# A change to a kernel

A Trainium2 kernel in raw Bass. Each change is traced through the code before it is run; then its result is given, and at the end why.

## The inputs

From the reference program:

~~~python
kernel_name = 'mk_adaln_attn_ffn_d1_seqx_r4_4112a3'
~~~

The reference program's inputs, by name, type and shape:

~~~text
x: float32 [8, 256, 512]
cond_2048: float32 [8, 512]
L0_cond_Wq: float32 [256, 256]
L0_cond_Wk: float32 [256, 256]
L0_cond_Wv: float32 [256, 256]
L0_cond_b: float32 [1]
L0_attn_Wq: float32 [512, 512]
L0_attn_Wk: float32 [512, 512]
L0_attn_Wv: float32 [512, 512]
L0_attn_Wo: float32 [512, 512]
L0_cond2_W_ih: float32 [512, 1536]
L0_cond2_W_hh: float32 [512, 1536]
L0_cond2_b_ih: float32 [1536]
L0_cond2_b_hh: float32 [1536]
L0_ffn_gate_w: float32 [8, 512]
L0_ffn_gate_b: float32 [8]
L0_ffn_bias: float32 [8]
L0_ffn_w1: float32 [8, 352, 512]
L0_ffn_b1: float32 [8, 352]
L0_ffn_w2: float32 [8, 512, 352]
L0_ffn_b2: float32 [8, 512]
~~~

## The kernel

This version passes the check below. Parts that the changes do not touch are left out, as marked.

~~~python
from contextlib import ExitStack
import concourse.bass as bass
from concourse import mybir
F32 = mybir.dt.float32
F16 = mybir.dt.float16
BF16 = mybir.dt.bfloat16
I32 = mybir.dt.int32
ALU = mybir.AluOpType
ACT = mybir.ActivationFunctionType
AX = mybir.AxisListType
P = 128
B, S, D = 8, 256, 512
KD = D // P
# ... lines 14 to 22 left out
NQ = G3 // P
NE, HF = 8, 352
TOK = B * S
FC = (HF + P - 1) // P
HL = HF - (FC - 1) * P
SPT = 32
TT = SPT * B
NT = S // SPT
HFP = FC * P
EH = NE // 2
C_ID = 0
C_DESC8 = C_ID + P
C_ALL = C_DESC8 + NE
# ... lines 36 to 46 left out
def program(nc, ins, out):
    ctx = ExitStack()
    with ctx:
        def sb(stack, name, shape, dt=F32):
            return stack.enter_context(nc.sbuf_tensor(name, shape, dt))
        def sem(stack, name):
            return stack.enter_context(nc.semaphore(name))
        ps = ctx.enter_context(nc.psum_tensor("ps", [P, 8, 512], F32))
        cst = sb(ctx, "cst", [P, C_ALL])
        x1T = sb(ctx, "x1T", [P, KD, S, B])
        ident = cst[:, C_ID:C_ID + P]
        att = ExitStack()
        with att:
            hT = sb(att, "hT", [P, KD, B, S])
            first_attention_uniform_and_general(nc, ins, ps, cst, ident, x1T, hT, sb, sem)
            second_attention(nc, ins, ps, cst, ident, x1T, hT, sb, sem)
        gru_and_ffn(nc, ins, out, ps, cst, ident, x1T, sb, sem)
def first_attention_uniform_and_general(nc, ins, ps, cst, ident, x1T, hT, sb, sem):
    st = ExitStack()
    with st:
# ... lines 67 to 71 left out
        top = sb(st, "top", [B, 1])
# ... lines 73 to 102 left out
        with nc.Block() as block:
            @block.sync
            def _(sp):
                sp.dma_start(mask[:, :], ins["cond"]).then_inc(d_mask, 16)
                sp.dma_start(b0[:, :], ins["cond_b"]).then_inc(d_mask, 16)
                sp.dma_start(cst[:, :], ins["consts"]).then_inc(d_cst, 16)
# ... lines 109 to 113 left out
                sp.dma_start(wv[:, :, :], ins["cond_WvT"].rearrange("(k p) o -> p k o", p=P)).then_inc(d_wv, 16)
                sp.dma_start(x1T[:, :, :, :].rearrange("p k s b -> p k (s b)"),
                             ins["xT"].rearrange("(k p) n -> p k n", p=P)).then_inc(d_xT, 16)
# ... lines 117 to 122 left out
            def _(dve):
                n = [0]
                def step(ins_):
                    n[0] += 1
                    ins_.then_inc(v_step, 1)
                    dve.wait_ge(v_step, n[0])
# ... lines 129 to 140 left out
                nc.vector.scalar_tensor_tensor(out=bias[:, :], in0=mask[:, :], scalar=bz[:, 0:1],
                                               in1=pen[:, :], op0=ALU.mult, op1=ALU.add).then_inc(v_rows, 1)
# ... lines 143 to 158 left out
            def _(pe):
# ... lines 160 to 166 left out
                for b in range(B):
                    bank = b % 4
# ... lines 169 to 309 left out
def second_attention(nc, ins, ps, cst, ident, x1T, hT, sb, sem):
    st = ExitStack()
    with st:
# ... lines 313 to 323 left out
        tmp = sb(st, "tmp", [P, KD, S])
# ... lines 325 to 355 left out
        v_d = sem(st, "v_d")
# ... lines 357 to 368 left out
        with nc.Block() as block:
            @block.sync
            def _(sp):
                sp.dma_start(tab[:, :], ins["table"]).then_inc(d_tab, 16)
                for t, name in ((wq, "attn_WqT"), (wk, "attn_WkT"), (wv, "attn_WvT"), (wo, "attn_WoT")):
                    sp.dma_start(t[:, :, :], ins[name].rearrange("(k p) o -> p k o", p=P)).then_inc(d_w, 16)
# ... lines 375 to 381 left out
            def _(pe):
# ... lines 383 to 387 left out
                def scores(b, r, h):
                    n = b * (2 * NH) + r * NH + h
                    bank = h % 4
# ... lines 391 to 412 left out
                with pe.Fori(0, B) as b:
# ... lines 414 to 436 left out
                    for h in range(NH + 1):
                        if h < NH:
                            scores(b, 0, h)
                        if h >= 1:
                            g = h - 1
                            pe.wait_ge(v_d, b * NH + g + 1)
# ... lines 443 to 452 left out
                    for h in range(NH + 2):
# ... lines 454 to 456 left out
                        if 0 <= g < NH:
# ... lines 458 to 464 left out
                            bank = 4 + g % 2
# ... lines 466 to 492 left out
            def _(act):
                def exps(b, r, h):
# ... lines 495 to 506 left out
                    bank = h % 4
# ... lines 508 to 547 left out
            def _(dve):
# ... lines 549 to 558 left out
                def maxima(b, r, h):
                    n = b * (2 * NH) + r * NH + h
                    dve.wait_ge(p_s, n + 2)
                    bank = h % 4
# ... lines 563 to 570 left out
                with dve.Fori(0, B) as b:
# ... lines 572 to 586 left out
                    for h in range(NH + 1):
                        if h < NH:
                            maxima(b, 0, h)
                        if h >= 1:
                            g = h - 1
                            recip(b, 0, g)
                            nc.vector.tensor_copy(rdiag[:, g, :, g], rl[:, 0, g, :]).then_inc(v_d, 1)
                    dve.wait_ge(p_c, (b + 1) * NH)
                    c = [0]
                    def step(i_):
                        c[0] += 1
                        i_.then_inc(v_k, 1)
                        dve.drain()
# ... lines 600 to 639 left out
                            nc.vector.tensor_scalar(En[:, g % 2, P:P + S], E[:, g % 2, P:P + S], rl[:, 1, g, 1:2],
                                                    None, ALU.mult).then_inc(v_n, 1)
                    for m in range(KD):
                        dve.wait_ge(p_o, b * KD + m + 1)
                        xv = x1T[:, m, :, bass.ds(b, 1)].rearrange("p s a -> p (s a)")
                        nc.vector.tensor_tensor(xv, ps[:, m, 0:S], xv, ALU.add).then_inc(v_x, 1)
K_STEPS = 2 + 2 * (HEAVY // 8) + 5 * (HEAVY % 8)
# ... lines 647 to 653 stand in the diff
DOWN_AT = [[max(REST_AT[i] + 1, DOWN_FIRST + (2 * i + half) * (DOWN_LAST - DOWN_FIRST + 1) // (2 * NCH))
            for half in range(2)] for i in range(NCH)]
BCAST_AT = [GATE_AT[e * FC] - 2 for e in range(NE)]
B2_AT = 5
TB = max(sum(ACT_AT[j] <= REST_AT[i] for j in range(i, NCH)) for i in range(NCH))
RING = max(sum(CAST_AT[j] <= DOWN_AT[i][1] for j in range(i, NCH)) for i in range(NCH))
assert all(UP_AT[i] > ACT_AT[i - 2] - 1 for i in range(2, NCH))
assert all(CAST_AT[i] > DOWN_AT[i - RING][1] for i in range(RING, NCH))
assert all(ACT_AT[i] > REST_AT[i - TB] for i in range(TB, NCH))
assert all(BCAST_AT[e] > BCAST_AT[e - 1] + 1 for e in range(1, NE)) and BCAST_AT[0] >= 4
assert all(BCAST_AT[e] + 1 > GATE_AT[(e - 1) * FC - 1] for e in range(2, NE))
assert DOWN_AT[NCH - 1][1] < SPT - 2
R_STEPS = 17
def gru_and_ffn(nc, ins, out, ps, cst, ident, x1T, sb, sem):
    top = ExitStack()
    with top:
        whf = sb(top, "whf", [P, KD, G3])
        w1f = sb(top, "w1f", [P, KD, 2, EH * HFP])
        w2f = sb(top, "w2f", [P, FC, 2, EH * D])
        gi = sb(top, "gi", [P, NQ, SPT, B])
        h32 = sb(top, "h32", [P, KD, B])
        hp = sb(top, "hp", [P, KD, 2, B], F16)
        gwp = sb(top, "gwp", [P, KD, 2, NE], F16)
        b1 = sb(top, "b1", [P, FC, NE])
# ... lines 678 to 693 stand in the diff
        stage = sb(st, "stage", [P, 4, TT])
        tmp = sb(st, "wtmp", [P, EH * D])
        bgi = sb(st, "bgi", [P, 2, NQ])
# ... lines 697 to 706 stand in the diff
        d_g = [sem(st, f"q_gi{j}") for j in range(4)]
        v_z = sem(st, "q_zero")
        v_b = sem(st, "q_bias")
        v_a = sem(st, "q_v")
        p_a = sem(st, "q_p")
        p_i = sem(st, "q_pi")
        a_i = sem(st, "q_ai")
        with nc.Block() as block:
            @block.sync
            def _(sp):
                sp.dma_start(wi[:, :, :], ins["W_ih"].rearrange("(k p) n -> p k n", p=P)).then_inc(d_i, 16)
                sp.dma_start(bgi[:, 0, :], ins["b_ih"]).then_inc(d_s, 16)
                sp.dma_start(bgi[:, 1, :], ins["b_hh"]).then_inc(d_s, 16)
                sp.dma_start(h32[:, :, :], ins["condT"].rearrange("(k p) b -> p k b", p=P)).then_inc(d_s, 16)
                sp.dma_start(gw[:, :, :], ins["gate_wT"].rearrange("(k p) e -> p k e", p=P)).then_inc(d_s, 16)
# ... lines 722 to 727 stand in the diff
                    sp.dma_start(b1[0:rows, c, :], ins["b1T"][c * P:c * P + rows]).then_inc(d_s, 16)
                sp.dma_start(whf[:, :, :], ins["W_hh"].rearrange("(k p) n -> p k n", p=P)).then_inc(d_w, 16)
                for k in range(KD):
                    sp.dma_start(w1f[:, k, :, :].rearrange("p a (e h) -> p (a e) h", h=HFP)[:, :, 0:HF],
                                 ins["w1T"][k * P:(k + 1) * P, :].rearrange("p (e h) -> p e h", h=HF)).then_inc(d_w, 16)
                for c in range(FC):
                    rows = P if c < FC - 1 else HL
                    sp.dma_start(w2f[0:rows, c, :, :].rearrange("p a n -> p (a n)"),
                                 ins["w2T"][c * P:c * P + rows].rearrange("p e d -> p (e d)")).then_inc(d_w, 16)
                with sp.Fori(0, NT) as t:
                    for q in range(NQ):
                        sp.wait_ge(a_i, t * NQ + q + 2)
                        sp.dma_start(gi_d[:, q, bass.ds(t * SPT, SPT), :].rearrange("p s b -> p (s b)"),
                                     stage[:, q % 4, :]).then_inc(d_g[q % 4], 16)
                for j in range(4):
                    sp.wait_ge(d_g[j], 16 * NT * NQ // 4 + 16)
            @block.tensor
            def _(pe):
                pe.wait_ge(d_i, 16)
                pe.wait_ge(v_a, 9)
                for i in range(6):
                    last = nc.tensor.transpose(ps[0:1, 6 + i // 3, (i % 3) * P:(i % 3 + 1) * P], mxa[:, i:i + 1], ident)
# ... lines 750 to 752 left out
                with pe.Fori(0, NT) as t:
                    for q in range(NQ):
                        if q < 4:
                            pe.wait_ge(a_i, t * NQ + 1)
                        else:
                            pe.wait_ge(a_i, t * NQ + q - 2)
# ... lines 759 to 765 left out
            def _(act):
                act.wait_ge(v_b, 1)
                act.nop().then_inc(a_i, 1)
                with act.Fori(0, NT) as t:
                    for q in range(NQ):
                        act.wait_ge(d_g[q % 4], t * (16 * NQ // 4) + 16 * (q // 4) + 16)
                        act.wait_ge(p_i, t * NQ + q + 1)
# ... lines 773 to 775 left out
            def _(pool):
                for j in range(4):
                    pool.nop().then_inc(d_g[j], 16)
                nc.gpsimd.memset(w1f[:, :, :, :].rearrange("p k a (e h) -> p (k a e) h", h=HFP)[:, :, HF:HFP], 0.0)\
                    .then_inc(v_z, 1)
                pool.wait_ge(v_z, 1)
                nc.gpsimd.memset(w2f[HL:P, FC - 1, :, :], 0.0).then_inc(v_z, 1)
                pool.wait_ge(v_z, 2)
                nc.gpsimd.memset(b1[:, :, :], 0.0).then_inc(v_z, 1)
            @block.vector
            def _(dve):
                n = [0]
                def step(i_):
                    n[0] += 1
                    i_.then_inc(v_a, 1)
                    dve.wait_ge(v_a, n[0])
# ... lines 792 to 807 stand in the diff
                    big(mx[:, O_WHH, k:k + 1], whf[:, k, :])
                    big(mx[:, O_W1, k:k + 1], w1f[:, k, :, :])
                for c in range(FC):
                    last = big(mx[:, O_W2, c:c + 1], w2f[:, c, :, :])
                step(last)
                step(nc.vector.tensor_reduce(mxa[:, :], mx[:, :, :], AX.X, ALU.max))
# ... lines 814 to 823 left out
                step(nc.vector.tensor_scalar(sc[:, 0:6], ps[:, 6, 0:6], 1e-6, None, ALU.max))
                def pow2(i, j):
                    step(nc.vector.tensor_scalar(sc[:, i:j].bitcast(I32), sc[:, i:j].bitcast(I32), 0x7F800000, None,
                                                 ALU.bitwise_and))
                def times(o, a, b, f=1.0):
                    step(nc.vector.tensor_scalar(sc[:, o:o + 1], sc[:, a:a + 1], sc[:, b:b + 1], f, ALU.mult, ALU.mult))
                def inverse(o, a, f=1.0):
                    step(nc.vector.reciprocal(sc[:, o:o + 1], sc[:, a:a + 1]))
                    if f != 1.0:
                        step(nc.vector.tensor_scalar(sc[:, o:o + 1], sc[:, o:o + 1], f, None, ALU.mult))
                pow2(0, 6)
                for o, a in ((S_H, O_H), (S_WHH, O_WHH), (S_W1, O_W1), (S_W2, O_W2), (S_GW, O_GW)):
                    inverse(o, a, 2.0 ** 14)
                times(S_T, O_W1, O_H, 4.0 * D)
                step(nc.vector.scalar_tensor_tensor(out=sc[:, S_U:S_U + 1], in0=sc[:, O_B1:O_B1 + 1], scalar=2.0,
                                                    in1=sc[:, S_T:S_T + 1], op0=ALU.mult, op1=ALU.add))
                pow2(S_U, S_U + 1)
                step(nc.vector.reciprocal(sc[:, S_U:S_U + 1], sc[:, S_U:S_U + 1]))
                step(nc.vector.tensor_scalar(sc[:, S_U:S_U + 1], sc[:, S_U:S_U + 1], 2.0 ** 14, None, ALU.mult))
                times(S_T, S_WHH, S_H)
                inverse(S_UNG, S_T)
                times(S_UN1I, S_W1, S_H)
                inverse(S_UN1, S_UN1I)
                times(S_CB, S_U, S_UN1)
                times(S_UN2I, S_W2, S_U)
                inverse(S_UN2, S_UN2I)
                times(S_T, S_GW, S_H)
                inverse(S_UNR, S_T)
                def split(f32, s, width):
                    t = tmp[:, 0:width]
                    half = f32.bitcast(F16)
                    step(nc.vector.tensor_scalar(t, f32, sc[:, s:s + 1], None, ALU.mult))
                    step(nc.vector.tensor_copy(half[:, 0:width], t))
                    step(nc.vector.tensor_tensor(half[:, width:2 * width], t, half[:, 0:width], ALU.subtract))
                for k in range(KD):
                    split(whf[:, k, :], S_WHH, G3)
                for k in range(KD):
                    for a in range(2):
                        split(w1f[:, k, a, :], S_W1, EH * HFP)
# ... lines 863 to 868 stand in the diff
                step(nc.vector.tensor_scalar(gw[:, :, :], gw[:, :, :], sc[:, S_GW:S_GW + 1], None, ALU.mult))
                step(nc.vector.tensor_copy(gwp[:, :, 0, :], gw[:, :, :]))
                step(nc.vector.tensor_tensor(gwp[:, :, 1, :], gw[:, :, :], gwp[:, :, 0, :], ALU.subtract))
# ... lines 872 to 878 stand in the diff
    st = ExitStack()
    with st:
        s1 = sb(st, "s1", [P, 2, KD, B])
        rz = sb(st, "rz", [P, 2, KD, B])
        cn = sb(st, "cn", [P, KD, B])
# ... lines 884 to 890 stand in the diff
        m1 = sb(st, "m1", [P, 2])
        m2 = sb(st, "m2", [P, 2])
        o1 = sb(st, "o1", [P, 2, NE])
        o2 = sb(st, "o2", [P, 2, NE])
        cd = sb(st, "cd", [P, 2, NE])
        cm = sb(st, "cm", [P, 2])
# ... lines 897 to 900 left out
        cb = sb(st, "cb", [P, 2, TT])
        sg = sb(st, "sg", [P, 2, TT])
        tb = sb(st, "tb", [P, TB, TT])
        hh = sb(st, "hh", [P, RING, 2, TT], F16)
        d_g = [sem(st, "d_g0"), sem(st, "d_g1")]
        p_r = sem(st, "p_r")
        p_n = sem(st, "p_n")
        p_z = sem(st, "p_z")
        v_sr = sem(st, "v_sr")
# ... lines 910 to 918 stand in the diff
        v_cur = sem(st, "v_cur")
        p_sc = sem(st, "p_sc")
        v_rt = sem(st, "v_rt")
        a_g = sem(st, "a_g")
        p_ct = sem(st, "p_ct")
        v_ct = sem(st, "v_ct")
        p_bc = sem(st, "p_bc")
        a_cb = sem(st, "a_cb")
        p_up = sem(st, "p_up")
        a_sg = sem(st, "a_sg")
        v_t = sem(st, "v_t")
        v_u = sem(st, "v_u")
        a_h = sem(st, "a_h")
        g_l = sem(st, "g_l")
        p_dn = sem(st, "p_dn")
        v_y = sem(st, "v_y")
        d_o = sem(st, "d_o")
        def ready(eng, s, count):
            eng.wait_ge(s, count + 1)
        def start(eng, *sems):
            for s in sems:
                eng.nop().then_inc(s, 1)
        with nc.Block() as block:
            @block.sync
            def _(sp):
                def load(t, half):
                    s0 = half * (SPT // 2)
                    sp.dma_start(gi[:, :, s0:s0 + SPT // 2, :].rearrange("p q s b -> p q (s b)"),
                                 gi_d[:, :, bass.ds(t * SPT + s0, SPT // 2), :].rearrange("p q s b -> p q (s b)"))\
                        .then_inc(d_g[half], 16)
# ... lines 949 to 965 left out
                sp.wait_ge(d_o, 16 * NT)
            @block.tensor
            def _(pe):
# ... lines 969 to 997 left out
                def ffn_slice(f, s):
                    if s == 0:
                        ready(pe, v_cur, f + 1)
                        ready(pe, a_cb, f * NE)
                        for g in range(2):
                            for k in range(KD):
                                for hq in range(2):
                                    last = nc.tensor.matmul(
                                        ps[:, 3, g * 2 * NE:(g + 1) * 2 * NE],
                                        cur[:, k, hq, g * P // B:(g + 1) * P // B, :].rearrange("p s b -> p (s b)"),
                                        gwp[:, k, :, :].rearrange("p a e -> p (a e)"),
                                        start=(k == 0 and hq == 0 and g == 0), stop=(k == KD - 1 and hq == 1),
                                        skip_group_check=True)
                        last.then_inc(p_sc, 1)
                    if s == 3:
                        ready(pe, v_rt, (f + 1) * R_STEPS)
                        for g in range(2):
                            last = nc.tensor.transpose(ps[0:NE, 3, g * P:(g + 1) * P], comb[:, g, :], ident)
                        last.then_inc(p_ct, 1)
                    if B2_AT <= s < B2_AT + KD:
                        second_biases(f, s - B2_AT)
                    for e in range(NE):
                        if BCAST_AT[e] == s:
                            if e == 0:
                                ready(pe, v_ct, f + 1)
                            ready(pe, a_cb, f * NE + e)
                            nc.tensor.matmul(ps[:, 3, 0:TT], ident[0:NE, e:e + 1].broadcast_to((NE, P)),
                                             combT[:, :], start=True, stop=True).then_inc(p_bc, 1)
                    for i in range(NCH):
                        if UP_AT[i] == s:
                            up(f, i)
                        for half in range(2):
                            if DOWN_AT[i][half] == s:
# ... lines 1031 to 1042 stand in the diff
                    products(0, 0).then_inc(p_r, 1)
                    products(1, 2).then_inc(p_n, 1)
                    products(2, 1).then_inc(p_z, 1)
                def tile(t, recur, ffn):
                    for s in range(SPT):
                        if recur:
                            step(t * SPT + s)
                        if ffn:
                            ffn_slice(t - 1, s)
                start(pe, p_r, p_n, p_z, p_sc, p_ct, p_bc, p_up, p_dn)
                tile(0, True, False)
                with pe.Fori(1, NT) as t:
                    tile(t, True, True)
# ... lines 1056 to 1071 stand in the diff
                    nc.scalar.activation(nxt[:, :, :, s, :].rearrange("p k a b -> p (k a) b"),
# ... lines 1073 to 1079 stand in the diff
                    for i in range(NCH):
                        e, c = i // FC, i % FC
                        if ACT_AT[i] == s:
                            ready(act, p_up, f * NCH + i + 1)
                            ready(act, v_t, f * NCH + max(i - 1, 0))
                            nc.scalar.activation(sg[:, i % 2, :], ps[:, 6 + i % 2, 0:TT], ACT.Sigmoid,
                                                 bias=b1[:, c, e:e + 1],
                                                 scale=sc[:, S_UN1:S_UN1 + 1]).then_inc(a_sg, 1)
                    for e in range(NE):
                        if BCAST_AT[e] + 1 == s:
                            ready(act, p_bc, f * NE + e + 1)
                            ready(act, v_u, f * NCH + max((e - 1) * FC, 0))
                            nc.scalar.activation(cb[:, e % 2, :], ps[:, 3, 0:TT], ACT.Copy,
                                                 scale=sc[:, S_CB:S_CB + 1]).then_inc(a_cb, 1)
                    for i in range(NCH):
                        if CAST_AT[i] == s:
                            ready(act, v_u, f * NCH + i + 1)
                            ready(act, p_dn, f * NCH + max(i - RING + 1, 0))
                            nc.scalar.activation(hh[:, i % RING, 0, :], tb[:, i % TB, :], ACT.Copy).then_inc(a_h, 1)
# ... lines 1099 to 1107 stand in the diff
                with act.Fori(1, NT) as t:
                    tile(t, True, True)
# ... lines 1110 to 1140 stand in the diff
                    return ps[:, bank, 0:KD * 2 * B].rearrange("p (g a b) -> p g a b", a=2, b=B)
                un_g = sc[:, S_UNG:S_UNG + 1]
                def add_scaled(o, products_, addend, done):
                    nc.vector.scalar_tensor_tensor(out=o, in0=products_, scalar=un_g, in1=addend,
                                                   op0=ALU.mult, op1=ALU.add).then_inc(done, 1)
                def step(n, s):
                    ready(dve, p_r, n + 1)
                    add_scaled(s1[:, 0, :, :], of_bank(0)[:, :, 0, :], gi[:, 0:KD, s, :], v_sr)
                    ready(dve, v_sr, n * 2 + 1)
                    add_scaled(s1[:, 0, :, :], of_bank(0)[:, :, 1, :], s1[:, 0, :, :], v_sr)
                    ready(dve, a_r, n + 1)
                    ready(dve, p_n, n + 1)
# ... lines 1153 to 1179 stand in the diff
                bc = lambda x: x.unsqueeze(2).broadcast_to((P, 2, NE))
                desc = cst[:, C_DESC8:C_DESC8 + NE].unsqueeze(1).broadcast_to((P, 2, NE))
                def choose(f, s):
                    c = [{0: 0, 1: 7, 2: 14}[s]]
                    def link(i_):
                        c[0] += 1
                        i_.then_inc(v_rt, 1)
                        ready(dve, v_rt, f * R_STEPS + c[0])
                    sp = ps[:, 3, 0:4 * NE].rearrange("p (g a e) -> p g a e", g=2, a=2)
                    un = sc[:, S_UNR:S_UNR + 1]
                    tt = nc.vector.tensor_tensor
                    if s == 0:
                        ready(dve, p_sc, f + 1)
                        link(nc.vector.scalar_tensor_tensor(out=scr[:, :, :], in0=sp[:, :, 0, :], scalar=un,
                                                            in1=gb[:, :].unsqueeze(1).broadcast_to((P, 2, NE)),
                                                            op0=ALU.mult, op1=ALU.add))
                        link(nc.vector.scalar_tensor_tensor(out=scr[:, :, :], in0=sp[:, :, 1, :], scalar=un,
                                                            in1=scr[:, :, :], op0=ALU.mult, op1=ALU.add))
# ... lines 1198 to 1202 left out
                    if s == 1:
                        link(nc.vector.scalar_tensor_tensor(out=scr[:, :, :], in0=o1[:, :, :], scalar=-3e38,
                                                            in1=scr[:, :, :], op0=ALU.mult, op1=ALU.add))
# ... lines 1206 to 1210 left out
                        link(tt(dg[:, :], m1[:, :], m2[:, :], ALU.subtract))
                    if s == 2:
# ... lines 1213 to 1215 left out
                        link(tt(comb[:, :, :], o1[:, :, :], o2[:, :, :], ALU.add))
                def ffn_slice(f, s):
                    if s < 3:
                        choose(f, s)
                    if s == 3:
                        ready(dve, p_ct, f + 1)
# ... lines 1222 to 1238 stand in the diff
                        for m in range(2 * (s - SPT + 2), 2 * (s - SPT + 2) + 2):
                            xr = x1T[:, m, bass.ds(f * SPT, SPT), :].rearrange("p s b -> p (s b)")
                            nc.vector.scalar_tensor_tensor(out=xr, in0=ps[:, 4 + m // 2, (m % 2) * TT:(m % 2 + 1) * TT],
                                                           scalar=sc[:, S_UN2:S_UN2 + 1], in1=xr,
                                                           op0=ALU.mult, op1=ALU.add).then_inc(v_y, 1)
                def tile(t, recur, ffn):
                    for s in range(SPT):
                        if recur:
                            if s % (SPT // 2) == 0:
                                dve.wait_ge(d_g[s // (SPT // 2)], t * 16 + 16)
                            step(t * SPT + s, s)
                        if ffn:
                            ffn_slice(t - 1, s)
                    if recur:
                        ready(dve, a_ar, t * SPT + SPT)
                        if ffn:
                            ready(dve, p_up, t * NCH)
# ... lines 1256 to 1262 stand in the diff
                tile(NT, False, True)
def constants():
    import numpy as np
    i = np.arange(P)
    own = np.concatenate([np.eye(P, dtype=np.float32),
                          np.broadcast_to(np.arange(NE, 0, -1, dtype=np.float32), (P, NE))], axis=1)
# ... lines 1269 to 1287 left out
def kernel(x, cond_2048, L0_cond_Wq, L0_cond_Wk, L0_cond_Wv, L0_cond_b, L0_attn_Wq, L0_attn_Wk, L0_attn_Wv,
# ... lines 1289 to 1294 left out
    heads = [n(w).reshape(NH, DH1, KS, P).transpose(0, 3, 2, 1) for w in (L0_cond_Wq, L0_cond_Wk, L0_cond_Wv)]
    own, table = constants()
    arrays = {
# ... lines 1298 to 1300 left out
        "xT": n(x).transpose(2, 1, 0).reshape(D, S * B),
        "cond": n(cond_2048),
        "condT": n(cond_2048).T,
        "cond_b": np.broadcast_to(n(L0_cond_b).reshape(1, 1), (B, 1)),
        "cond_WvT": n(L0_cond_Wv).T,
        "cond_Wh": np.stack(heads, axis=3),
        "attn_WqT": n(L0_attn_Wq).T,
        "attn_WkT": n(L0_attn_Wk).T,
        "attn_WvT": n(L0_attn_Wv).T,
        "attn_WoT": n(L0_attn_Wo).T,
        "W_ih": n(L0_cond2_W_ih),
# ... lines 1312 to 1317 stand in the diff
        "w1T": n(L0_ffn_w1).transpose(2, 0, 1).reshape(D, NE * HF),
        "b1T": n(L0_ffn_b1).T,
        "w2T": n(L0_ffn_w2).transpose(2, 0, 1),
        "b2": n(L0_ffn_b2),
    }
    arrays = {k: np.ascontiguousarray(v) for k, v in arrays.items()}
    nc = bacc.Bacc("TRN2", target_bir_lowering=False, num_devices=1)
    ins = {k: nc.dram_tensor(f"in_{k}", v.shape, mybir.dt.from_np(v.dtype), kind="ExternalInput").ap()
           for k, v in arrays.items()}
    out = nc.dram_tensor("out_0", (D, S * B), F32, kind="ExternalOutput").ap()
    program(nc, ins, out)
    r = run_bass_kernel_spmd(nc, [{f"in_{k}": v for k, v in arrays.items()}], core_ids=[0])
    got = r.results[0]["out_0"]
    return np.ascontiguousarray(got.reshape(D, S, B).transpose(2, 1, 0))
~~~

## The check

Each version is built for the chip and then run in the instruction-level simulator with its race detector on. The run must end, and the outputs must be finite and agree with the reference within bounds. A version can fail by a data race, a semaphore race, a deadlock, NaN or inf, wrong values, a read of memory that it has not written, or a refusal by the build. The simulator fills memory that was never written with NaN and refuses most reads of bytes that still belong to an earlier tile. The race detector takes semaphore waits and drains, with what follows from them, as order. Queue order serves between TensorE's matmuls and transposes, except in the row-tile case below; on another engine it does not order a compute instruction's write after an earlier compute instruction's read, whatever the distance. It also counts as data races, when nothing orders them, two engines on one PSUM bank and 32-partition quadrant, reads included; two matmuls from different row tiles of one tiling mode into one bank and quadrant; and two Pool instructions in which different Q7 cores both read or both write the same 16 partitions, the cores being counted from each operand's start partition. A wait on an engine's compute instruction covers its earlier compute instructions. Most reads of SBUF or PSUM bytes last written under another tensor's name are refused, padding included.

## Change 1, to the kernel above

~~~diff
--- before.py
+++ after.py
@@ -647,7 +647,7 @@
 NCH = NE * FC
 UP_AT = [1 + i for i in range(NCH)]
 ACT_AT = [x + 1 for x in UP_AT]
-GATE_AT = [max(ACT_AT[i], 6 + 2 * (i // FC) + i % FC // 2) for i in range(NCH)]
+GATE_AT = [max(ACT_AT[i] + 1, 6 + 2 * (i // FC) + i % FC // 2) for i in range(NCH)]
 CAST_AT = [x + 1 for x in GATE_AT]
 REST_AT = [x + 2 for x in GATE_AT]
 DOWN_FIRST, DOWN_LAST = 9, SPT - 3
@@ -678,16 +678,17 @@
         b1s = sb(top, "b1s", [P, FC, NE])
         b2 = sb(top, "b2", [NE, D])
         gb = sb(top, "gb", [P, NE])
-        bhn = sb(top, "bhn", [P, KD, B])
+        bhp = sb(top, "bhp", [2, D], F16)
+        ones2 = sb(top, "ones2", [2, 2 * B], F16)
         sc = sb(top, "sc", [P, N_SC])
         gi_d = nc.dram_tensor("gi_d", [P, NQ, S, B], F32).ap()
-        prepare(nc, ins, ps, cst, ident, x1T, whf, w1f, w2f, gi_d, h32, hp, gwp, b1, b1s, b2, gb, bhn, sc, sb, sem)
+        prepare(nc, ins, ps, cst, ident, x1T, whf, w1f, w2f, gi_d, h32, hp, gwp, b1, b1s, b2, gb, bhp, ones2, sc, sb, sem)
         recurrence_and_ffn(nc, ins, out, ps, cst, ident, x1T, whf, w1f, w2f, gi, gi_d, h32, hp, gwp, b1, b1s, b2, gb,
-                           bhn, sc, sb, sem)
+                           bhp, ones2, sc, sb, sem)
 O_WHH, O_H, O_W1, O_W2, O_GW, O_B1 = range(6)
-S_H, S_WHH, S_W1, S_W2, S_GW, S_UNG, S_UN1, S_UN1I, S_CB, S_UN2, S_UN2I, S_UNR, S_U, S_T = range(6, 20)
-N_SC = 20
-def prepare(nc, ins, ps, cst, ident, x1T, whf, w1f, w2f, gi_d, h32, hp, gwp, b1, b1s, b2, gb, bhn, sc, sb, sem):
+S_H, S_NH, S_WHH, S_W1, S_W2, S_GW, S_UNG, S_UN1, S_UN1I, S_CB, S_UN2, S_UN2I, S_UNR, S_U, S_T = range(6, 21)
+N_SC = 21
+def prepare(nc, ins, ps, cst, ident, x1T, whf, w1f, w2f, gi_d, h32, hp, gwp, b1, b1s, b2, gb, bhp, ones2, sc, sb, sem):
     st = ExitStack()
     with st:
         wi = sb(st, "wi", [P, KD, G3])
@@ -697,10 +698,11 @@
         bsum = sb(st, "bsum", [P, NQ])
         gw = sb(st, "gw", [P, KD, NE])
         gb2 = sb(st, "gb2", [P, 2, NE])
-        mx = sb(st, "mx", [P, 6, 4])
+        mx = sb(st, "mx", [P, 6, KD + 1])
         mxa = sb(st, "mxa", [P, 6])
         mx1 = sb(st, "mx1", [1, 6])
         ones1 = sb(st, "ones1", [1, P])
+        bh32 = sb(st, "bh32", [2, D])
         d_i = sem(st, "q_wi")
         d_s = sem(st, "q_small")
         d_w = sem(st, "q_big")
@@ -722,6 +724,7 @@
                 sp.dma_start(gb2[:, 0, :], ins["gate_b"].broadcast_to((P, NE))).then_inc(d_s, 16)
                 sp.dma_start(gb2[:, 1, :], ins["bias"].broadcast_to((P, NE))).then_inc(d_s, 16)
                 sp.dma_start(b2[:, :], ins["b2"]).then_inc(d_s, 16)
+                sp.dma_start(bh32[:, :], ins["b_hh_n"].broadcast_to((2, D))).then_inc(d_s, 16)
                 sp.wait_ge(v_z, 3)
                 for c in range(FC):
                     rows = P if c < FC - 1 else HL
@@ -792,16 +795,17 @@
                 def big(o, i_):
                     return nc.vector.tensor_reduce(o, i_, AX.XY if len(i_.shape) == 3 else AX.X, ALU.max,
                                                    apply_absolute_value=True)
-                dve.wait_ge(d_s, 16 * (7 + FC))
+                dve.wait_ge(d_s, 16 * (8 + FC))
                 step(nc.vector.tensor_copy(bsum[:, :], bgi[:, 0, :]))
                 nc.vector.tensor_tensor(bsum[:, 0:2 * KD], bgi[:, 0, 0:2 * KD], bgi[:, 1, 0:2 * KD], ALU.add)\
                     .then_inc(v_b, 1)
-                step(nc.vector.tensor_copy(bhn[:, :, :], bgi[:, 1, 2 * KD:NQ].unsqueeze(2).broadcast_to((P, KD, B))))
+                step(nc.vector.memset(ones2[:, :], 0.0))
                 step(nc.vector.tensor_tensor(gb[:, :], gb2[:, 0, :], gb2[:, 1, :], ALU.add))
                 step(nc.vector.memset(mx[:, :, :], 0.0))
                 step(nc.vector.memset(ones1[:, :], 1.0))
                 big(mx[:, O_H, 0:1], h32[:, :, :])
                 big(mx[:, O_GW, 0:1], gw[:, :, :])
+                big(mx[:, O_WHH, KD:KD + 1], bgi[:, 1, 2 * KD:NQ])
                 step(big(mx[:, O_B1, 0:1], b1[:, :, :]))
                 dve.wait_ge(d_w, 16 * (1 + KD + FC))
                 for k in range(KD):
@@ -863,6 +867,14 @@
                 for c in range(FC):
                     for a in range(2):
                         split(w2f[:, c, a, :], S_W2, EH * D)
+                bhi = tmp[0:2, 0:D // 2].bitcast(F16)
+                step(nc.vector.tensor_copy(ones2[:, 0:B], sc[0:2, S_H:S_H + 1].broadcast_to((2, B))))
+                step(nc.vector.tensor_scalar(bh32[:, :], bh32[:, :], sc[0:2, S_WHH:S_WHH + 1], None, ALU.mult))
+                step(nc.vector.tensor_copy(bhi, bh32[:, :]))
+                step(nc.vector.tensor_tensor(bh32[:, :], bh32[:, :], bhi, ALU.subtract))
+                step(nc.vector.tensor_scalar(bh32[:, :], bh32[:, :], ident[0:2, 1:2], None, ALU.mult))
+                step(nc.vector.scalar_tensor_tensor(out=bhp[:, :], in0=bhi, scalar=ident[0:2, 0:1],
+                                                    in1=bh32[:, :], op0=ALU.mult, op1=ALU.add))
                 step(nc.vector.tensor_scalar(h32[:, :, :], h32[:, :, :], sc[:, S_H:S_H + 1], None, ALU.mult))
                 step(nc.vector.tensor_copy(hp[:, :, 0, :], h32[:, :, :]))
                 step(nc.vector.tensor_tensor(hp[:, :, 1, :], h32[:, :, :], hp[:, :, 0, :], ALU.subtract))
@@ -872,7 +884,7 @@
                 step(nc.vector.tensor_scalar(b1s[:, :, :], b1[:, :, :], sc[:, S_UN1I:S_UN1I + 1], None, ALU.mult))
                 step(nc.vector.tensor_scalar(b2[:, :], b2[:, :], sc[0:NE, S_UN2I:S_UN2I + 1], None, ALU.mult))
 def recurrence_and_ffn(nc, ins, out, ps, cst, ident, x1T, whf, w1f, w2f, gi, gi_d, h32, hp, gwp, b1, b1s, b2, gb,
-                       bhn, sc, sb, sem):
+                       bhp, ones2, sc, sb, sem):
     whp = whf[:, :, :].bitcast(F16).rearrange("p k (w q n) -> p k w q n", w=2, q=3)
     w1p = w1f[:, :, :, :].rearrange("p k a n -> p (k a) n").bitcast(F16)
     w2p = w2f[:, :, :, :].rearrange("p c a n -> p (c a) n").bitcast(F16)
@@ -884,7 +896,8 @@
         ab = sb(st, "ab", [P, KD, 2, B])
         hn = sb(st, "hn", [P, KD, B])
         nn = sb(st, "nn", [P, KD, B])
-        dh = sb(st, "dh", [P, KD, B])
+        omz = sb(st, "omz", [P, KD, B])
+        zh = sb(st, "zh", [P, KD, B])
         nxt = sb(st, "nxt", [P, KD, 2, SPT, B], F16)
         cur = sb(st, "cur", [P, KD, 2, SPT, B], F16)
         scr = sb(st, "scr", [P, 2, NE])
@@ -910,9 +923,8 @@
         a_r = sem(st, "a_r")
         v_sz = sem(st, "v_sz")
         a_z = sem(st, "a_z")
-        g_c = sem(st, "g_c")
         v_ab = sem(st, "v_ab")
-        v_d = sem(st, "v_d")
+        v_z = sem(st, "v_z")
         a_t = sem(st, "a_t")
         v_h = sem(st, "v_h")
         a_ar = sem(st, "a_ar")
@@ -1031,12 +1043,16 @@
                                 down(f, i, half)
                 def products(bank, q):
                     for g in range(KD):
+                        if q == 2:
+                            nc.tensor.matmul(ps[:, bank, g * 2 * B:(g + 1) * 2 * B], bhp[:, g * P:(g + 1) * P],
+                                             ones2[:, :], start=True, stop=False)
                         for k in range(KD):
                             for w in range(2):
                                 last = nc.tensor.matmul(ps[:, bank, g * 2 * B:(g + 1) * 2 * B],
                                                         whp[:, k, w, q, g * P:(g + 1) * P],
                                                         hp[:, k, :, :].rearrange("p a b -> p (a b)"),
-                                                        start=(k == 0 and w == 0), stop=(k == KD - 1 and w == 1))
+                                                        start=(k == 0 and w == 0 and q != 2),
+                                                        stop=(k == KD - 1 and w == 1))
                     return last
                 def step(n):
                     ready(pe, v_h, n * 4)
@@ -1056,16 +1072,17 @@
                 tile(NT, False, True)
             @block.scalar
             def _(act):
-                def step(n, t, s):
+                def step(n):
                     def unary(o, i_, func, done):
                         nc.scalar.activation(o.rearrange("p g b -> p (g b)"), i_.rearrange("p g b -> p (g b)"), func)\
                             .then_inc(done, 1)
                     ready(act, v_sr, (n + 1) * 2)
                     unary(rz[:, 0, :, :], s1[:, 0, :, :], ACT.Sigmoid, a_r)
+                    ready(act, v_sz, (n + 1) * 2)
+                    unary(rz[:, 1, :, :], s1[:, 1, :, :], ACT.Sigmoid, a_z)
                     ready(act, v_ab, (n + 1) * 3)
                     unary(nn[:, :, :], hn[:, :, :], ACT.Tanh, a_t)
-                    ready(act, v_sz, (n + 1) * 2)
-                    unary(rz[:, 1, :, :], s1[:, 1, :, :], ACT.Sigmoid, a_z)
+                def keep(n, t, s):
                     ready(act, v_h, (n + 1) * 4)
                     if s == 0:
                         ready(act, v_cur, t)
@@ -1073,7 +1090,7 @@
                                          hp[:, :, :, :].rearrange("p k a b -> p (k a) b"), ACT.Copy)\
                         .then_inc(a_ar, 1)
                 def ffn_slice(f, s):
-                    if s == 1:
+                    if s == 2:
                         ready(act, v_rt, f * R_STEPS + 14)
                         nc.scalar.activation(g1[:, 0, :], dg[:, :], ACT.Sigmoid)
                         nc.scalar.activation(g1[:, 1, :], dg[:, :], ACT.Sigmoid, scale=-1.0).then_inc(a_g, 1)
@@ -1099,9 +1116,11 @@
                 def tile(t, recur, ffn):
                     for s in range(SPT):
                         if recur:
-                            step(t * SPT + s, t, s)
+                            step(t * SPT + s)
                         if ffn:
                             ffn_slice(t - 1, s)
+                        if recur:
+                            keep(t * SPT + s, t, s)
                 act.preload_act_table_set("sigmoid_and_others")
                 start(act, a_r, a_z, a_t, a_ar, a_g, a_cb, a_sg, a_h)
                 tile(0, True, False)
@@ -1110,31 +1129,19 @@
                 tile(NT, False, True)
             @block.gpsimd
             def _(pool):
-                def step(n, s):
-                    ready(pool, a_r, n + 1)
-                    nc.gpsimd.tensor_tensor(cn[:, :, :], rz[:, 0, :, :], bhn[:, :, :], ALU.mult).then_inc(g_c, 1)
-                    ready(pool, g_c, n * 2 + 1)
-                    nc.gpsimd.tensor_tensor(cn[:, :, :], cn[:, :, :], gi[:, 2 * KD:NQ, s, :], ALU.add)\
-                        .then_inc(g_c, 1)
                 def ffn_slice(f, s):
                     for i in range(NCH):
                         if REST_AT[i] == s:
                             ready(pool, a_h, f * NCH + i + 1)
                             nc.gpsimd.tensor_tensor(hh[:, i % RING, 1, :], tb[:, i % TB, :], hh[:, i % RING, 0, :],
                                                     ALU.subtract).then_inc(g_l, 1)
-                def tile(t, recur, ffn):
+                def tile(t):
                     for s in range(SPT):
-                        if recur:
-                            if s % (SPT // 2) == 0:
-                                pool.wait_ge(d_g[s // (SPT // 2)], t * 16 + 16)
-                            step(t * SPT + s, s)
-                        if ffn:
-                            ffn_slice(t - 1, s)
-                start(pool, g_c, g_l)
-                tile(0, True, False)
+                        ffn_slice(t - 1, s)
+                start(pool, g_l)
                 with pool.Fori(1, NT) as t:
-                    tile(t, True, True)
-                tile(NT, False, True)
+                    tile(t)
+                tile(NT)
             @block.vector
             def _(dve):
                 def of_bank(bank):
@@ -1153,27 +1160,25 @@
                     nc.vector.tensor_tensor(ab[:, :, :, :], of_bank(1),
                                             rz[:, 0, :, :].unsqueeze(2).broadcast_to((P, KD, 2, B)), ALU.mult)\
                         .then_inc(v_ab, 1)
+                    ready(dve, p_z, n + 1)
+                    add_scaled(s1[:, 1, :, :], of_bank(2)[:, :, 0, :], gi[:, KD:2 * KD, s, :], v_sz)
                     ready(dve, v_ab, n * 3 + 1)
-                    ready(dve, g_c, (n + 1) * 2)
-                    add_scaled(hn[:, :, :], ab[:, :, 0, :], cn[:, :, :], v_ab)
+                    add_scaled(hn[:, :, :], ab[:, :, 0, :], gi[:, 2 * KD:NQ, s, :], v_ab)
+                    ready(dve, v_sz, n * 2 + 1)
+                    add_scaled(s1[:, 1, :, :], of_bank(2)[:, :, 1, :], s1[:, 1, :, :], v_sz)
                     ready(dve, v_ab, n * 3 + 2)
                     add_scaled(hn[:, :, :], ab[:, :, 1, :], hn[:, :, :], v_ab)
-                    ready(dve, p_z, n + 1)
-                    add_scaled(s1[:, 1, :, :], of_bank(2)[:, :, 0, :], gi[:, KD:2 * KD, s, :], v_sz)
-                    ready(dve, v_sz, n * 2 + 1)
-                    add_scaled(s1[:, 1, :, :], of_bank(2)[:, :, 1, :], s1[:, 1, :, :], v_sz)
+                    ready(dve, a_z, n + 1)
+                    nc.vector.tensor_scalar(omz[:, :, :], rz[:, 1, :, :], sc[:, S_NH:S_NH + 1],
+                                            sc[:, S_H:S_H + 1], ALU.mult, ALU.add).then_inc(v_z, 1)
+                    nc.vector.tensor_tensor(zh[:, :, :], rz[:, 1, :, :], h32[:, :, :], ALU.mult).then_inc(v_z, 1)
+                    ready(dve, v_z, (n + 1) * 2)
                     ready(dve, a_t, n + 1)
-                    nc.vector.tensor_scalar(nn[:, :, :], nn[:, :, :], sc[:, S_H:S_H + 1], None, ALU.mult)\
-                        .then_inc(v_d, 1)
-                    ready(dve, v_d, n * 2 + 1)
-                    nc.vector.tensor_tensor(dh[:, :, :], h32[:, :, :], nn[:, :, :], ALU.subtract).then_inc(v_d, 1)
-                    ready(dve, v_d, n * 2 + 2)
-                    ready(dve, a_z, n + 1)
-                    nc.vector.tensor_tensor(dh[:, :, :], rz[:, 1, :, :], dh[:, :, :], ALU.mult).then_inc(v_h, 1)
+                    nc.vector.tensor_tensor(nn[:, :, :], nn[:, :, :], omz[:, :, :], ALU.mult).then_inc(v_h, 1)
                     ready(dve, a_ar, n)
                     ready(dve, v_h, n * 4 + 1)
-                    nc.vector.tensor_tensor(hp[:, :, 0, :], nn[:, :, :], dh[:, :, :], ALU.add).then_inc(v_h, 1)
-                    nc.vector.tensor_tensor(h32[:, :, :], nn[:, :, :], dh[:, :, :], ALU.add).then_inc(v_h, 1)
+                    nc.vector.tensor_tensor(hp[:, :, 0, :], nn[:, :, :], zh[:, :, :], ALU.add).then_inc(v_h, 1)
+                    nc.vector.tensor_tensor(h32[:, :, :], nn[:, :, :], zh[:, :, :], ALU.add).then_inc(v_h, 1)
                     ready(dve, v_h, n * 4 + 3)
                     nc.vector.tensor_tensor(hp[:, :, 1, :], h32[:, :, :], hp[:, :, 0, :], ALU.subtract)\
                         .then_inc(v_h, 1)
@@ -1222,17 +1227,19 @@
                         nc.vector.tensor_copy(combT[:, :], ps[0:NE, 3, 0:TT]).then_inc(v_ct, 1)
                     for i in range(NCH):
                         e, c = i // FC, i % FC
+                        if GATE_AT[i] == s:
+                            ready(dve, a_cb, f * NE + e + 1)
+                            ready(dve, v_t, f * NCH + i + 1)
+                            nc.vector.tensor_tensor(tb[:, i % TB, :], tb[:, i % TB, :], cb[:, e % 2, :], ALU.mult)\
+                                .then_inc(v_u, 1)
+                    for i in range(NCH):
+                        e, c = i // FC, i % FC
                         if ACT_AT[i] == s:
                             ready(dve, a_sg, f * NCH + i + 1)
                             ready(dve, g_l, f * NCH + max(i - TB + 1, 0))
                             nc.vector.scalar_tensor_tensor(out=tb[:, i % TB, :], in0=ps[:, 6 + i % 2, 0:TT],
                                                            scalar=b1s[:, c, e:e + 1], in1=sg[:, i % 2, :],
                                                            op0=ALU.add, op1=ALU.mult).then_inc(v_t, 1)
-                        if GATE_AT[i] == s:
-                            ready(dve, a_cb, f * NE + e + 1)
-                            ready(dve, v_t, f * NCH + i + 1)
-                            nc.vector.tensor_tensor(tb[:, i % TB, :], tb[:, i % TB, :], cb[:, e % 2, :], ALU.mult)\
-                                .then_inc(v_u, 1)
                     if s >= SPT - 2:
                         if s == SPT - 2:
                             ready(dve, p_dn, (f + 1) * NCH)
@@ -1256,7 +1263,7 @@
                         nc.vector.tensor_copy(cur[:, :, :, :, :].rearrange("p k a s b -> p (k a s b)"),
                                               nxt[:, :, :, :, :].rearrange("p k a s b -> p (k a s b)"))\
                             .then_inc(v_cur, 1)
-                start(dve, v_sr, v_sz, v_ab, v_d, v_h, v_cur, v_rt, v_ct, v_t, v_u, v_y)
+                start(dve, v_sr, v_sz, v_ab, v_z, v_h, v_cur, v_rt, v_ct, v_t, v_u, v_y)
                 tile(0, True, False)
                 with dve.Fori(1, NT) as t:
                     tile(t, True, True)
@@ -1312,6 +1319,7 @@
         "W_hh": n(L0_cond2_W_hh),
         "b_ih": n(L0_cond2_b_ih).reshape(NQ, P).T,
         "b_hh": n(L0_cond2_b_hh).reshape(NQ, P).T,
+        "b_hh_n": n(L0_cond2_b_hh)[2 * D:].reshape(1, D),
         "gate_wT": n(L0_ffn_gate_w).T,
         "gate_b": n(L0_ffn_gate_b).reshape(1, NE),
         "bias": n(L0_ffn_bias).reshape(1, NE),
~~~

### Trace

1. The hunks, in order.
 - `GATE_AT` gains `ACT_AT[i] + 1`. CAST, REST, DOWN, BCAST, `TB` and `RING` follow from it.
 - `bhn` is replaced by `bhp` [2,512] F16 and `ones2` [2,16] F16. `S_NH` enters the index list, and `N_SC` goes from 20 to 21.
 - `mx` becomes [P,6,5]. `bh32` [2,512] is new, loaded by one more DMA on `d_s`, and the wait becomes `16 * (8 + FC)`.
 - `ones2` is zeroed and column KD of the `O_WHH` row is filled. A new block builds `ones2` and `bhp`.
 - `dh` goes; `omz` and `zh` come. `g_c` and `v_d` go; `v_z` comes.
 - PE: a bias matmul for q == 2 into bank 1. ACT: sigmoid z before tanh, the copy moved to `keep`, and `g1` at s == 2.
 - Pool: the step is removed. DVE: reordered step, `omz`/`zh`, and gate before act. Host: `b_hh_n`.

2. Schedule asserts. NCH = 24, ACT = 2+i, GATE = max(3+i, 6+2(i//3)+(i%3)//2).
 - For i = 0, 1, 2 GATE is 6, 6, 7. For i = 12 it is 15. For i = 23 it is 26, so CAST is 27 and REST is 28.
 - DOWN for i = 23: half 0 is max(29, 9+46·21//48 = 29) = 29, and half 1 is 29. `DOWN_AT[NCH - 1][1] < SPT - 2` reads 29 < 30 and holds.
 - BCAST is 4, 6, 8, 10, 13, 16, 19, 22, so gaps of at least 2 satisfy the `+ 1` assert. For e = 7, 23 > GATE[17] = 20. For e = 2, 9 > GATE[2] = 7.
 - UP = 1+i > i-1 holds. `TB` and `RING` are computed from the same lists.

3. Small DMAs. The passing code waited for 7 + FC and one DMA is added, so 8 + FC agrees. The host's `b_hh_n` is (1, D), broadcast to two rows of `bh32`, all 2 x 512 written.

4. Are `ones2` and `bhp` right?
 - `ones2` is zeroed whole, then columns 0..7 take `S_H` on partitions 0 and 1. Columns 8..15 stay 0.
 - `bhi` is `tmp[0:2, 0:256]` seen as 512 F16 values. It is written by a copy before its reads, and each `step` waits on `v_a`.
 - `ident[0:2, 1:2]` is (0,1), so row 0 of the low part becomes 0. `ident[0:2, 0:1]` is (1,0), so row 0 holds high and row 1 holds low.
 - The matmul adds S_WHH·S_H·b to half a = 0 and zero to half a = 1. `un_g` undoes the scale after the multiplication by r, so hn = r·(Wh+b)+gi, as intended.

5. Accumulation in bank 1. For q == 2 the bias matmul has `start=True, stop=False`, and the later ones have `start=(... and q != 2)`, which is False. The groups g run one after another. A start at g+1 clears bits of finished columns only, and PSUM keeps data when bits are cleared. K = 2 starts at partition 0 like the rest, so no other row tile start arises.

6. ACT and DVE order in a step.
 - ACT waits `v_sr` 2, then `v_sz` 2, then `v_ab` 3. DVE issues both `v_sz` adds before the last `v_ab`, and none of them needs `a_z`.
 - DVE then waits `a_z`, writes `omz` and `zh`, waits `v_z` (n+1)·2 and `a_t`, and multiplies into `nn` (`v_h` 4n+1).
 - `ready(dve, a_ar, n)` needs keep(n-1). That follows ACT's slice s-1, whose waits (`v_t`, `v_u`) come from DVE slices up to s-2, and whose PE waits need no later step. No cycle appears.
 - At s == 2 ACT waits for `v_rt` 14, reached by DVE in slice 1. DVE's choose(2) needs `a_g`, which ACT gives after step 2. This also runs.

7. Is the `hp` copy safe? `keep` reads `hp` after `v_h` (n+1)·4, and DVE rewrites `hp` only after `a_ar` n+1. `h32` is written after `zh` has been read, and the `v_z` wait covers that read.

8. Gate before act on DVE. At slice s, gate i reads `tb[i % TB]` filled at an earlier slice and waits `v_t` for i+1. For i = 23 the act falls at slice 25 and the gate at 26. The wait can be met by earlier issue.

9. Removed Pool waits. DVE waits `d_g` itself before `gi`, and Pool no longer reads `gi`. The sync lines 949 to 965, which guard the reload of `gi`, are left out, so nothing is claimed from them.

10. Operands of the new `omz`: `tensor_scalar(omz, rz[:, 1], sc[:, S_NH:S_NH + 1], sc[:, S_H:S_H + 1], ALU.mult, ALU.add)`. It is meant as S_H − S_H·z, so `S_NH` must hold −S_H. Who writes column S_NH = 7?
 - `tensor_scalar(sc[:, 0:6], ...)` and `pow2(0, 6)` write columns 0 to 5.
 - The inverse loop lists S_H, S_WHH, S_W1, S_W2 and S_GW: columns 6, 8, 9, 10, 11. S_NH is absent.
 - `times`, `inverse`, the `S_U` lines and `S_T` write UNG, UN1I, UN1, CB, UN2I, UN2, UNR, U and T. None is S_NH.
 - The hunk after the splits writes `ones2`, `bh32`, `bhi`, `bhp`, `h32` and `hp`, and no `sc` column. The tail writes `gw`, `gwp`, `b1s` and `b2`.

11. Could an omitted line write it? Lines 814 to 823 are left out and unchanged by the diff. The name `S_NH` did not exist before, so they cannot name it. Only a whole-tensor fill of `sc` could cover it, and none is printed. Such a fill with 0 would give omz = S_H rather than S_H·(1−z), hence wrong values.

12. First read: step n = 0 of tile 0 in `recurrence_and_ffn`. `sc` sits above `whf`, `w1f`, `w2f` and `gi`, in space the attention phase may or may not have used. Either column 7 was never written, or it holds bytes of a released tensor's name. In the first case column 7 holds the NaN fill.

13. Weighing. The schedule, bias matmul, semaphores and orders trace clean. The certain fault on every schedule is the read of `sc[:, S_NH:S_NH + 1]`, which no printed line writes. It is met in the first recurrence step. The forecast is a read of unwritten memory. Wrong values would need an unseen fill.

Verdict before the run: it reads memory that it has not written, or goes out of bounds (chance of passing: 4 in 100).

### Result

The version read memory that it had not written, or went out of bounds.

~~~text
RuntimeError: Attempt to read data for sbuf tensor sc (id: 80) accessed memory that's potentially conflicting with
  - dg (line 51, 
~~~

## Trying a fix

Steps 10 and 12 found this fault: `sc` (id 80) is read at unwritten column 7, `S_NH`. `dg`, made at line 51 in helper `sb`, is likely an earlier phase's owner of those bytes; the message is cut there. Column 7 needs −S_H beside the other scales, before the recurrence.

~~~diff
--- before.py
+++ after.py
@@ -839,4 +839,5 @@
                 for o, a in ((S_H, O_H), (S_WHH, O_WHH), (S_W1, O_W1), (S_W2, O_W2), (S_GW, O_GW)):
                     inverse(o, a, 2.0 ** 14)
+                step(nc.vector.tensor_scalar(sc[:, S_NH:S_NH + 1], sc[:, S_H:S_H + 1], -1.0, None, ALU.mult))
                 times(S_T, O_W1, O_H, 4.0 * D)
                 step(nc.vector.scalar_tensor_tensor(out=sc[:, S_U:S_U + 1], in0=sc[:, O_B1:O_B1 + 1], scalar=2.0,
~~~

The added line writes all 128 partitions of column 7 after `S_H` is final, and `step` waits for it, so `omz` becomes S_H·(1−z). It needs no space, and `step` keeps its own `v_a` count. What remains is a fault that the early stop hid: the unprinted sync waits on `gi`, or the range of `S_H` in F16 `ones2`. The printed orders of the reordered step hold, so passing is likely. Chance of passing: 85 in 100.

The patched version passed the check.

The run confirms that writing −S_H to column 7 cures the fault, with no other fault left for the check; the patched version was not run on a chip. One extra `step` wait in `prepare` is the only added order. The change is kept whole. That `dg` belongs to an earlier phase rests on left-out lines. The `ones2` range passed for these inputs alone.

## Why change 1 failed

The rule is the check's: most reads of SBUF or PSUM bytes last written under another tensor's name are refused, this one included. Before the change DVE scaled `nn` by `sc[:, S_H:S_H + 1]`, which the inverse loop fills, so the step read a written scale.

A chip would be harmed: by the code, `omz` would be z times leftover bytes plus S_H, and that enters the hidden state at every step. Not run on a chip.

The trace in hindsight. The forecast was right, decided by step 10, which listed the writers of `sc` and found none for column 7. Step 12 left two cases open, never written or a released tensor's bytes. The message points to the second.

Step 7 is false in "`h32` is written after `zh` has been read": the instruction writing `h32` itself reads `zh`. The `v_z` wait covers the earlier instruction that writes `zh` and reads the old `h32`. Its conclusion holds.

Step 11 rested on left-out lines 814 to 823. The new name shows only that they do not name `S_NH`; a slice by number could also have covered column 7, not only the fill of the whole tensor that the step allowed. The refusal of the read bears out that no such write came before it. Step 6 took `choose(2)`'s need of `a_g` from left-out lines. The schedule of step 2 and the orders of steps 6 and 8 bore no fault that the check could find once the patched version ran to its end.

To carry over. When a change adds a named column to a shared table of scalars and reads it, list every write to that table by column number and find the one that fills the new column before its first read. A loop over named columns does not pick up a new name inserted between them.
